# Residual add for half of one in-place tile moved from an accumulating DMA to a GpSimd add against a re-loaded copy of x, with a shared scratch buffer, a new load order and re-ordered stores

A Trainium2 kernel in raw Bass, reviewed for correctness before it was run.

## The reference

~~~python
import numpy as np
import jax
import jax.numpy as jnp
def _softmax(x, axis=-1):
    return jax.nn.softmax(x, axis=axis)
def _gelu(x):
    return jax.nn.gelu(x, approximate=True)
def _silu(x):
    return jax.nn.silu(x)
def _sigmoid(x):
    return jax.nn.sigmoid(x)
def _layernorm(x, axis=-1, eps=1e-5):
    m = jnp.mean(x, axis=axis, keepdims=True)
    v = jnp.var(x, axis=axis, keepdims=True)
    return (x - m) / jnp.sqrt(v + eps)
def _scatter_add(tgt, idx, src, axis=0):
    return tgt.at[idx].add(src)
def _segment_sum(src, seg, n):
    return jax.ops.segment_sum(src, seg, n)
kernel_name = 'mk_conv_preact_d1_conv_nchw512_abde29'
def setup_inputs(seed: int = 0):
    np.random.seed(seed)
    _w = jnp.asarray
    def _rec_inputs():
        import jax
        import jax.numpy as jnp
        _gk = jax.random.key(seed)
        x = -8.268e-05 + 0.9999 * jax.random.normal(jax.random.fold_in(_gk, 1), (32, 512, 56, 56), jnp.float32)
        return x
    x = _rec_inputs()
    def _L0_conv_setup():
        import jax, jax.numpy as jnp
        import numpy as np
        B, C, H, W = (32, 512, 56, 56)
        key = jax.random.key(seed)
        k1, k2, k3 = jax.random.split(key, 3)
        x = jax.random.normal(k1, (B, C, H, W), dtype=jnp.float32)
        scale = 1.0 / np.sqrt(C)
        W1 = jax.random.normal(k2, (C, C), dtype=jnp.float32) * scale
        W3 = jax.random.normal(k3, (C, C), dtype=jnp.float32) * scale
        return {'x': x, 'W1': W1, 'W3': W3}
    _L0_conv_all = _L0_conv_setup()
    _L0_conv_in = {k: v for k, v in _L0_conv_all.items() if k in ('W1', 'W3', )}
    del _L0_conv_all
    return {
        "x": x,
        "L0_conv_W1": _L0_conv_in["W1"],
        "L0_conv_W3": _L0_conv_in["W3"],
    }
def reference(x, L0_conv_W1, L0_conv_W3):
    import jax
    import jax.numpy as jnp
    def _L0_conv_ref(x, W1, W3):
        import jax, jax.numpy as jnp
        import numpy as np
        B, C, H, W = (32, 512, 56, 56)
        x = jax.nn.relu(x)
        avg_region = jnp.mean(x, axis=(2, 3), keepdims=True)
        peak_region = jnp.max(x, axis=(2, 3), keepdims=True)
        x = jnp.where(peak_region - avg_region < 0.5, 0.0, x)
        cmax = jnp.max(x, axis=1, keepdims=True)
        cmean = jnp.mean(x, axis=1, keepdims=True)
        bb = 1.0 - jnp.exp(-jnp.abs(cmax - cmean))
        x = bb * x
        x_max = jnp.max(x, axis=(2, 3), keepdims=True)
        pooled = jnp.mean(x, axis=(2, 3))
        control1 = jax.nn.sigmoid(pooled @ W1.T)[:, :, None, None]
        control3 = jax.nn.relu(pooled @ W3.T)
        control3 = jnp.where(control3 < 1.0, 1.2, control3)[:, :, None, None]
        thres = control1 * control3 * x_max
        return jnp.where(x < thres, 0.0, x)
    def _gn(v, G=32, eps=1e-5):
        B_, C_, H_, W_ = v.shape
        g = v.reshape(B_, G, C_ // G, H_, W_)
        m = jnp.mean(g, axis=(2, 3, 4), keepdims=True)
        s = jnp.var(g, axis=(2, 3, 4), keepdims=True)
        return ((g - m) / jnp.sqrt(s + eps)).reshape(v.shape)
    def _ln_c(v, eps=1e-6):
        m = jnp.mean(v, axis=1, keepdims=True)
        s = jnp.var(v, axis=1, keepdims=True)
        return (v - m) / jnp.sqrt(s + eps)
    def _ln_t(v, eps=1e-5):
        m = jnp.mean(v, axis=-1, keepdims=True)
        s = jnp.var(v, axis=-1, keepdims=True)
        return (v - m) / jnp.sqrt(s + eps)
    def _to_tokens(v):
        B_, C_, H_, W_ = v.shape
        return v.reshape(B_, C_, H_ * W_).transpose(0, 2, 1)
    def _from_tokens(t, like):
        B_, C_, H_, W_ = like.shape
        return t.transpose(0, 2, 1).reshape(B_, C_, H_, W_)
    x = x + _L0_conv_ref(_gn(x), L0_conv_W1, L0_conv_W3)
    return x
_drawn_inputs = setup_inputs
def setup_inputs(seed=0):
    import zlib
    import numpy as np
    out = dict(_drawn_inputs(seed))
    spreads = {}
    factors = {'L0_conv_W3': 7.162}
    for name, (base, spread) in spreads.items():
        noise = np.random.default_rng([zlib.crc32(name.encode()), seed]).standard_normal(out[name].shape)
        drawn = base * np.exp(spread * noise) if base else spread * noise
        out[name] = jnp.asarray(drawn.astype(out[name].dtype))
    for name, factor in factors.items():
        out[name] = (out[name] * factor).astype(out[name].dtype)
    return out
~~~

## The kernel before

This version passed the check below.

~~~python
from contextlib import ExitStack
import concourse.bass as bass
from concourse import mybir
F32 = mybir.dt.float32
FP8 = mybir.dt.float8e4
I32 = mybir.dt.int32
ALU = mybir.AluOpType
ACT = mybir.ActivationFunctionType
AX = mybir.AxisListType
P = 128
GROUPS = 32
GN_EPS = 1e-5
PEAK_MARGIN = 0.5
CONTROL_FLOOR = 1.0
CONTROL_DEFAULT = 1.2
SUBSET = 96
XCHUNK = 448
FOLD = 224
MEAN_ROW = 512
XR = 3
IN_PLACE = (0, 1)
KEPT_X = (2, 3)
LOAD_ORDER = (2, 0, 1, 3)
RELU_ORDER = (0, 1, 2, 3)
KEEP_ORDER = (0, 1, 2, 3)
class Steps:
    def __init__(self, eng, sem):
        self.eng, self.sem, self.done = eng, sem, 0
    def step(self, ins):
        self.done += 1
        ins.then_inc(self.sem, 1)
    def wait(self, back=0):
        if self.done > back:
            self.eng.wait_ge(self.sem, self.done - back)
def gated_sparsifier(nc, x, w1, w3, out):
    B, C, H, W = x.shape
    HW = H * W
    T = C // P
    HALF = HW // 2
    PER_GROUP = C // GROUPS
    NBLK = -(-HW // P)
    LAST_W = HW - P * (NBLK - 1)
    NT = -(-NBLK // 2)
    NX = HW // XCHUNK
    NM = -(-HW // MEAN_ROW)
    MEAN_COLS = MEAN_ROW // P
    GROUP_T = (0, 3, 6, 9, NT)
    NG = len(GROUP_T) - 1
    GBLK = [min(2 * t, NBLK) for t in GROUP_T]
    GPIX = [min(P * b, HW) for b in GBLK]
    GMAX = max(GPIX[g + 1] - GPIX[g] for g in range(NG))
    SUMS = ((0, 2), (2, 3), (3, 4))
    NS = len(SUMS)
    PIECES = ((0, HALF // 2), (HALF // 2, HALF), (HALF, HW))
    assert T == 4 and NBLK == 25 and LAST_W == 64 and NX * XCHUNK == HW and NM == 7 and GMAX == 832
    x_tiles = x.rearrange("b (t p) h w -> b p t (h w)", p=P)
    out_tiles = out.rearrange("b (t p) h w -> b p t (h w)", p=P)
    with ExitStack() as ctx:
        def sb(name, shape, dt=F32):
            return ctx.enter_context(nc.sbuf_tensor(name, shape, dt))
        def ps(name, shape):
            return ctx.enter_context(nc.psum_tensor(name, shape, F32))
        def sem(name):
            return ctx.enter_context(nc.semaphore(name))
        xs = sb("xs", [P, XR, T, HW])
        rs = sb("rs", [P, 2, len(KEPT_X), HW])
        wt = sb("wt", [P, 2, T, C])
        junk = sb("junk", [P, HW], FP8)
        rows = sb("rows", [P, C])
        control_sb = rows[:, :]
        mean_rows = rows[:, 0:MEAN_ROW]
        ident = sb("ident", [P, P])
        group_avg = sb("group_avg", [P, P])
        group_pick = sb("group_pick", [P, P])
        group_of = sb("group_of", [P, 8])
        row_group = sb("row_group", [P, 8])
        row_tile = sb("row_tile", [P, T])
        sel = sb("sel", [P, T, 32])
        chan_avg = sb("chan_avg", [P, 63])
        row_pick = sb("row_pick", [P, NM])
        ones = sb("ones", [P, 1])
        half_neg = sb("half_neg", [P, T])
        squares = sb("squares", [P, T + 2])
        row_sum = sb("row_sum", [P, 1])
        row_mean = sb("row_mean", [P, T])
        gst = sb("gst", [P, 2, T])
        gsq = sb("gsq", [P, T])
        gvar = sb("gvar", [P, T])
        geps = sb("geps", [P, T])
        rstd = sb("rstd", [P, T])
        shift = sb("shift", [P, T])
        tile_sum = sb("tile_sum", [P, T])
        warm = sb("warm", [P, 1])
        rsum = sb("rsum", [P, T])
        peak = sb("peak", [P, T])
        margin = sb("margin", [P, T])
        fails = sb("fails", [P, T])
        flag = sb("flag", [1, 1], I32)
        fold = sb("fold", [P, 2, FOLD])
        neg_mean = sb("neg_mean", [P, T])
        fkeep = sb("fkeep", [P, T])
        max_and_mean = sb("max_and_mean", [P, NM * MEAN_COLS, 2])
        diff = sb("diff", [P, NBLK])
        absd = sb("absd", [P, NBLK])
        bb = sb("bb", [P, NBLK])
        ymax_parts = sb("ymax_parts", [P, T, NG])
        ymax = sb("ymax", [P, T])
        pooled = sb("pooled", [P, T, NS])
        logits = sb("logits", [P, 2 * T])
        exp_neg = sb("exp_neg", [P, T])
        den = sb("den", [P, T])
        control1 = sb("control1", [P, T])
        c3_high = sb("c3_high", [P, T])
        c3_low = sb("c3_low", [P, T])
        control3 = sb("control3", [P, T])
        control = sb("control", [P, T])
        thres = sb("thres", [P, T])
        ps_turn = ps("ps_turn", [P, 2, 2, 512])
        ps_gate = ps("ps_gate", [P, 2, 1024])
        small0 = ps_gate[:, 0, GMAX:1024]
        small1 = ps_gate[:, 1, GMAX:1024]
        ps_mean_rows = ps_gate[:, 0, 512:512 + MEAN_ROW]
        ps_count = small0[0:1, P:P + 1]
        ps_group = small1[:, 0:2 * T].rearrange("p (a t) -> p a t", t=T)
        ps_rows_turned = ps_gate[:, 1, 512:512 + C]
        ps_logit_parts = ps_rows_turned.rearrange("p (o k m r) -> p m o k r", o=T, k=2, m=2)[:, :, :, :, 0:NS]
        ps_means = small0[:, P + 4:P + 4 + NM * MEAN_COLS].rearrange("p (i j) -> p i j", j=NM)
        mean_in_place = max_and_mean[:, :, :].rearrange("p (j i) c -> p i j c", i=MEAN_COLS)[:, :, :, 1]
        ps_rowsum = ps_gate[:, 1, 0:XCHUNK]
        ps_control_rows = ps_gate[:, 0, 0:C]
        ps_tile_sums = [ps_turn[:, n // 2, n % 2, 0:XCHUNK] for n in range(T)]
        x_loaded = [[[sem(f"x_loaded_{p}_{t}_{h}") for h in range(2)] for t in range(T)] for p in range(XR)]
        x_stored = [[[sem(f"x_stored_{p}_{t}_{h}") for h in range(2)] for t in range(T)] for p in range(XR)]
        x_added = [[[sem(f"x_added_{p}_{t}_{h}") for h in range(2)] for t in range(len(IN_PLACE))]
                   for p in range(XR)]
        w_loaded = [sem("w1_loaded"), sem("w3_loaded")]
        pool_const = sem("pool_const")
        ident_ready = sem("ident_ready")
        const_step = sem("const_step")
        consts_ready = sem("consts_ready")
        w_turned = sem("w_turned")
        wt_ready = sem("wt_ready")
        act_step = sem("act_step")
        dve_step = sem("dve_step")
        pool_step = sem("pool_step")
        mask_step = sem("mask_step")
        sx_summed = sem("sx_summed")
        first_tile_summed = sem("first_tile_summed")
        first_sum_ready = sem("first_sum_ready")
        first_mean_ready = sem("first_mean_ready")
        first_group_sums = sem("first_group_sums")
        first_group_copied = sem("first_group_copied")
        first_affine_ready = sem("first_affine_ready")
        out_added = [[sem(f"out_added_{t}_{h}") for h in range(2)] for t in range(len(IN_PLACE))]
        x_in_out = [[sem(f"x_in_out_{t}_{h}") for h in range(2)] for t in range(len(IN_PLACE))]
        squared = sem("squared")
        row_mean_ready = sem("row_mean_ready")
        group_sums = sem("group_sums")
        group_copied = sem("group_copied")
        affine_ready = sem("affine_ready")
        relu_done = sem("relu_done")
        fails_ready = sem("fails_ready")
        count_ready = sem("count_ready")
        flag_ready = sem("flag_ready")
        r_final = sem("r_final")
        t_filled = sem("t_filled")
        t_read = sem("t_read")
        mean_rows_mm = sem("mean_rows_mm")
        mean_rows_copied = sem("mean_rows_copied")
        means_mm = sem("means_mm")
        means_ready = sem("means_ready")
        diffed = sem("diffed")
        bb_ready = sem("bb_ready")
        bb_rows = sem("bb_rows")
        gated = sem("gated")
        pooled_ready = sem("pooled_ready")
        control_rows = sem("control_rows")
        control_copied = sem("control_copied")
        logits_mm = sem("logits_mm")
        logits_ready = sem("logits_ready")
        exp_neg_ready = sem("exp_neg_ready")
        kept = sem("kept")
        added = sem("added")
        added_last = sem("added_last")
        def x_tile(s, t):
            return xs[:, s % XR, t, :]
        def r_tile(s, t):
            if t in IN_PLACE:
                return x_tile(s, t)
            return rs[:, s % 2, t - KEPT_X[0], :]
        def half(tile, h):
            return tile[:, HALF * h:HALF * (h + 1)]
        def dram_half(tiles, s, t, h):
            return tiles[s:s + 1, :, t, HALF * h:HALF * (h + 1)].rearrange("b p f -> (b p) f")
        def wait_loaded(eng, s, t):
            for h in range(2):
                eng.wait_ge(x_loaded[s % XR][t][h], 16 * (s // XR + 1))
        def gpix(tile, g, upto=None):
            return tile[:, GPIX[g]:GPIX[g + 1 if upto is None else upto]]
        block = ctx.enter_context(nc.Block())
        @block.sync
        def _(sp):
            def load(s, t, h):
                if s >= XR:
                    sp.wait_ge(x_stored[s % XR][t][h], 16 * (s // XR))
                sp.dma_start(half(x_tile(s, t), h), dram_half(x_tiles, s, t, h)
                             ).then_inc(x_loaded[s % XR][t][h], 16)
            def store(s, t, h):
                if s == B - 1:
                    sp.wait_ge(added_last, 2 * (t - KEPT_X[0]) + h + 1)
                elif t in IN_PLACE:
                    sp.wait_ge(x_added[s % XR][t][h], 16 * (s // XR + 1))
                else:
                    sp.wait_ge(added, 4 * s + 2 * (t - KEPT_X[0]) + h + 1)
                sp.dma_start(dram_half(out_tiles, s, t, h), half(x_tile(s, t), h)
                             ).then_inc(x_stored[s % XR][t][h], 16)
            for t in LOAD_ORDER:
                for h in range(2):
                    load(0, t, h)
            for m, w in enumerate((w1, w3)):
                sp.dma_start(rs[:, 1, m, 0:T * C].rearrange("p (k c) -> p k c", k=T),
                             w.rearrange("(k p) c -> p k c", p=P)).then_inc(w_loaded[m], 16)
            for s in range(1, XR):
                for t in LOAD_ORDER:
                    for h in range(2):
                        load(s, t, h)
            for s in range(B - 1):
                nxt = s + XR
                def reload(t, h):
                    if nxt < B:
                        load(nxt, t, h)
                    elif nxt == B and t in IN_PLACE:
                        sp.dma_start(dram_half(out_tiles, B - 1, t, h), dram_half(x_tiles, B - 1, t, h)
                                     ).then_inc(x_in_out[t][h], 16)
                store(s, 2, 0)
                store(s, 0, 0)
                store(s, 0, 1)
                store(s, 2, 1)
                store(s, 1, 0)
                store(s, 1, 1)
                reload(2, 0)
                store(s, 3, 0)
                reload(0, 0)
                reload(0, 1)
                reload(2, 1)
                store(s, 3, 1)
                reload(1, 0)
                reload(1, 1)
                reload(3, 0)
                reload(3, 1)
            for t in KEPT_X:
                for h in range(2):
                    store(B - 1, t, h)
            for p in range(XR):
                for t in range(T):
                    for h in range(2):
                        if p == (B - 1) % XR and t in IN_PLACE:
                            sp.wait_ge(x_stored[p][t][h], 16 * ((B - 1 - p) // XR))
                            sp.wait_ge(out_added[t][h], 16)
                        else:
                            sp.wait_ge(x_stored[p][t][h], 16 * ((B - 1 - p) // XR + 1))
        @block.tensor
        def _(pe):
            def turn(s, i):
                n = NT * s + i
                if n >= 2:
                    pe.wait_ge(t_read, n - 1)
                for b in range(2 * i, min(2 * i + 2, NBLK)):
                    w = min(P, HW - P * b)
                    for t in range(T):
                        mm = pe.transpose(ps_turn[0:w, n % 2, b - 2 * i, P * t:P * (t + 1)],
                                          r_tile(s, t)[:, P * b:P * b + w], ident[:, :])
                mm.then_inc(t_filled, 1)
            def mean_rows_of(s):
                if s > 0:
                    pe.wait_ge(gated, T * (NG * s - 1))
                for n in range(T * NM):
                    t, j, k = n // NM, n % NM, n % 4
                    w = min(MEAN_ROW, HW - MEAN_ROW * j)
                    mm = pe.matmul(ps_mean_rows[32 * k:32 * k + 32, 0:w], chan_avg[:, 31 - j:63 - j],
                                   r_tile(s, t)[:, MEAN_ROW * j:MEAN_ROW * j + w], start=(n < 4),
                                   stop=(n >= T * NM - 4), skip_group_check=True, tile_position=(0, 32 * k))
                mm.then_inc(mean_rows_mm, 1)
            def turn_means(s):
                pe.wait_ge(mean_rows_copied, s + 1)
                for i in range(MEAN_COLS):
                    mm = pe.matmul(ps_means[:, i, :], mean_rows[:, P * i:P * (i + 1)], row_pick[:, :],
                                   start=True, stop=True)
                mm.then_inc(means_mm, 1)
            def spread(s, g):
                n = NG * s + g
                if n >= 2:
                    pe.wait_ge(gated, T * (n - 1))
                pe.wait_ge(bb_ready, n + 1)
                for b in range(GBLK[g], GBLK[g + 1]):
                    w = min(P, HW - P * b)
                    first = P * (b - GBLK[g])
                    mm = pe.matmul(ps_gate[:, g % 2, first:first + w], bb[0:w, b:b + 1].to_broadcast([w, P]),
                                   ident[0:w, 0:w], start=True, stop=True)
                mm.then_inc(bb_rows, 1)
            def keep_clock(s, n):
                pe.wait_ge(t_read, NT * s + NT - 1)
                for _ in range(n):
                    pe.matmul(ps_turn[:, NT * (s + 1) % 2, 0, :], ident[:, :], wt[:, 0, 0, :], start=True,
                              stop=True, skip_group_check=True)
            def sum_x(s, tiles):
                if s > 1:
                    pe.wait_ge(gated, NG * T * (s - 1))
                for n in tiles:
                    t = LOAD_ORDER[n]
                    wait_loaded(pe, s, t)
                    for c in range(NX):
                        q = NX * n + c
                        k = q % 4
                        mm = pe.matmul(ps_rowsum[32 * k:32 * k + 32, :], sel[:, t, :],
                                       x_tile(s, t)[:, XCHUNK * c:XCHUNK * (c + 1)],
                                       start=(q < 4), stop=(q >= NX * T - 4),
                                       skip_group_check=True, tile_position=(0, 32 * k))
                if n == T - 1:
                    mm.then_inc(sx_summed, 1)
            def first_tile_sum(n):
                t = LOAD_ORDER[n]
                wait_loaded(pe, 0, t)
                for c in range(NX):
                    k = c % 4
                    mm = pe.matmul(ps_tile_sums[n][32 * k:32 * k + 32, :], sel[:, t, :],
                                   x_tile(0, t)[:, XCHUNK * c:XCHUNK * (c + 1)], start=(c < 4), stop=(c >= NX - 4),
                                   skip_group_check=True, tile_position=(0, 32 * k))
                mm.then_inc(first_tile_summed, 1)
            def first_group_stats(n):
                t = LOAD_ORDER[n]
                pe.wait_ge(first_mean_ready, n + 1)
                if n > 0:
                    pe.wait_ge(first_group_copied, n)
                pe.matmul(ps_group[:, 0, t:t + 1], group_pick[:, :], row_mean[:, t:t + 1], start=True, stop=True)
                pe.wait_ge(squared, n + 3)
                mm = pe.matmul(ps_group[:, 1, t:t + 1], group_avg[:, :], squares[:, t:t + 1], start=True,
                               stop=(n > 0), skip_group_check=True)
                if n == 0:
                    for part in range(2):
                        mm = pe.matmul(ps_group[:, 1, t:t + 1], group_avg[:, :], squares[:, T + part:T + part + 1],
                                       start=False, stop=(part == 1), skip_group_check=True)
                mm.then_inc(first_group_sums, 1)
            def group_stats(s):
                pe.wait_ge(row_mean_ready, s)
                if s > 1:
                    pe.wait_ge(logits_ready, s - 1)
                pe.matmul(ps_group[:, 0, :], group_pick[:, :], row_mean[:, :], start=True, stop=True)
                pe.wait_ge(squared, (T + 2) * (s + 1))
                first = LOAD_ORDER[0]
                pe.matmul(ps_group[:, 1, :], group_avg[:, :], squares[:, 0:T], start=True, stop=False,
                          skip_group_check=True)
                for part in range(2):
                    mm = pe.matmul(ps_group[:, 1, first:first + 1], group_avg[:, :],
                                   squares[:, T + part:T + part + 1], start=False, stop=(part == 1),
                                   skip_group_check=True)
                mm.then_inc(group_sums, 1)
            def count_fails(s):
                pe.wait_ge(fails_ready, s + 1)
                for t in range(T):
                    mm = pe.matmul(ps_count, fails[:, t:t + 1], ones[:, :], start=(t == 0), stop=(t == T - 1))
                mm.then_inc(count_ready, 1)
            def control_products(s, products):
                for k in products:
                    pe.wait_ge(pooled_ready, NS * T * s + T * (NS - 1) + k + 1)
                    for m in range(2):
                        first = 32 * (m + 2 * (k % 2))
                        mm = pe.matmul(ps_control_rows[first:first + NS, :], pooled[:, k, :], wt[:, m, k, :],
                                       start=(k < 2), stop=(k >= T - 2), skip_group_check=True,
                                       tile_position=(0, first))
                if k == T - 1:
                    mm.then_inc(control_rows, 1)
            def control_logits(s):
                pe.wait_ge(control_copied, s + 1)
                for o in range(T):
                    mm = pe.transpose(ps_rows_turned[:, P * o:P * (o + 1)], control_sb[:, P * o:P * (o + 1)],
                                      ident[:, :])
                mm.then_inc(logits_mm, 1)
            pe.wait_ge(consts_ready, 1)
            pe.wait_ge(ident_ready, 1)
            first_tile_sum(0)
            for n in range(1, T):
                first_tile_sum(n)
                first_group_stats(n - 1)
            first_group_stats(T - 1)
            for m in range(2):
                pe.wait_ge(w_loaded[m], 16)
                for k in range(T):
                    n = T * m + k
                    if n < 4:
                        pe.wait_ge(first_sum_ready, n + 1)
                    else:
                        pe.wait_ge(wt_ready, n - 3)
                    for c in range(T):
                        mm = pe.transpose(ps_turn[:, n // 2 % 2, n % 2, P * c:P * (c + 1)],
                                          rs[:, 1, m, C * c + P * k:C * c + P * (k + 1)], ident[:, :])
                    mm.then_inc(w_turned, 1)
            pe.wait_ge(wt_ready, 2 * T)
            count_fails(0)
            for s in range(B):
                pe.wait_ge(r_final, s + 1)
                turn(s, 0)
                turn(s, 1)
                if s > 0:
                    control_products(s - 1, range(T))
                turn(s, 2)
                if s > 0:
                    control_logits(s - 1)
                mean_rows_of(s)
                if s + 1 < B:
                    sum_x(s + 1, range(0, 2))
                turn_means(s)
                if s + 1 < B:
                    sum_x(s + 1, range(2, T))
                turn(s, 3)
                if s + 1 < B:
                    group_stats(s + 1)
                turn(s, 4)
                turn(s, 5)
                turn(s, 6)
                spread(s, 0)
                turn(s, 7)
                turn(s, 8)
                spread(s, 1)
                turn(s, 9)
                turn(s, 10)
                turn(s, 11)
                turn(s, 12)
                spread(s, 2)
                keep_clock(s, 3)
                spread(s, 3)
                if s + 1 < B:
                    count_fails(s + 1)
                    keep_clock(s, 2)
                else:
                    keep_clock(s, 6)
            control_products(B - 1, range(T))
            control_logits(B - 1)
        @block.scalar
        def _(act):
            steps = Steps(act, act_step)
            junk_step = Steps(act, squared)
            def square(s, t, cols, part):
                junk_step.wait()
                junk_step.step(act.activation(junk[:, cols], x_tile(s, t)[:, cols], ACT.Square,
                                              scale=float(HW) ** -0.5, accum_out=squares[:, part:part + 1],
                                              saturate=False))
            def square_piece(s, part):
                t = LOAD_ORDER[0]
                act.wait_ge(x_loaded[s % XR][t][part // 2], 16 * (s // XR + 1))
                square(s, t, slice(*PIECES[part]), T + part if part < 2 else t)
            def square_tile(s, n):
                t = LOAD_ORDER[n]
                wait_loaded(act, s, t)
                square(s, t, slice(0, HW), t)
            def row_means(s):
                act.wait_ge(sx_summed, s)
                junk_step.wait()
                steps.step(act.activation(junk[:, 0:XCHUNK], ps_rowsum, ACT.Identity,
                                          scale=-1.0 / (PER_GROUP * HW), accum_out=row_sum[:, :],
                                          saturate=False))
                steps.wait()
                act.activation(row_mean[:, :], row_tile[:, :], ACT.Identity, scale=row_sum[:, :]
                               ).then_inc(row_mean_ready, 1)
            def copy_group(s):
                act.wait_ge(group_sums, s)
                act.activation(gst[:, :, :], ps_group, ACT.Identity).then_inc(group_copied, 1)
            def relu(s, t):
                if s == 0:
                    act.wait_ge(first_affine_ready, LOAD_ORDER.index(t) + 1)
                else:
                    act.wait_ge(affine_ready, s)
                if t in KEPT_X and s == 1:
                    act.wait_ge(w_turned, 2 * T)
                if t in KEPT_X and s >= 2:
                    act.wait_ge(added, 4 * (s - 2) + 2 * (t - KEPT_X[0]) + 2)
                act.activation(r_tile(s, t), x_tile(s, t), ACT.Relu, bias=shift[:, t:t + 1],
                               scale=rstd[:, t:t + 1], accum_out=rsum[:, t:t + 1]).then_inc(relu_done, 1)
            def copy_mean_rows(s):
                act.wait_ge(mean_rows_mm, s + 1)
                act.activation(mean_rows[:, :], ps_mean_rows, ACT.Identity).then_inc(mean_rows_copied, 1)
            def copy_means(s):
                act.wait_ge(means_mm, s + 1)
                act.activation(mean_in_place, ps_means, ACT.Identity, scale=-1.0).then_inc(means_ready, 1)
            def gate_values(s, g):
                c = slice(GBLK[g], GBLK[g + 1])
                act.wait_ge(diffed, NG * s + g + 1)
                steps.step(act.activation(absd[:, c], diff[:, c], ACT.Abs))
                steps.wait()
                steps.step(act.activation(absd[:, c], absd[:, c], ACT.Exp, scale=-1.0))
                steps.wait()
                act.activation(bb[:, c], absd[:, c], ACT.Identity, scale=-1.0, bias=ones[:, :]
                               ).then_inc(bb_ready, 1)
            def pool_sum(s, j, t):
                a, b = SUMS[j]
                act.wait_ge(gated, NG * T * s + T * (b - 1) + t + 1)
                y = gpix(r_tile(s, t), a, b)
                act.activation(y, y, ACT.Identity, accum_out=pooled[:, t, j:j + 1]).then_inc(pooled_ready, 1)
            def copy_control(s):
                act.wait_ge(control_rows, s + 1)
                act.activation(control_sb, ps_control_rows, ACT.Identity).then_inc(control_copied, 1)
            def control_exp(s):
                act.wait_ge(logits_ready, s + 1)
                act.activation(exp_neg[:, :], logits[:, 0:T], ACT.Exp, scale=-1.0).then_inc(exp_neg_ready, 1)
            act.wait_ge(ident_ready, 1)
            act.activation(warm[:, :], ident[:, 0:1], ACT.Square)
            act.wait_ge(consts_ready, 1)
            for part in range(3):
                square_piece(0, part)
            square_tile(0, 1)
            relu(0, LOAD_ORDER[0])
            square_tile(0, 2)
            relu(0, LOAD_ORDER[1])
            square_tile(0, 3)
            relu(0, LOAD_ORDER[2])
            relu(0, LOAD_ORDER[3])
            for s in range(B):
                has_next = s + 1 < B
                if has_next:
                    square_piece(s + 1, 0)
                if s > 0:
                    copy_control(s - 1)
                if has_next:
                    square_piece(s + 1, 1)
                if s > 0:
                    control_exp(s - 1)
                if has_next:
                    square_piece(s + 1, 2)
                    square_tile(s + 1, 1)
                    square_tile(s + 1, 2)
                copy_mean_rows(s)
                if has_next:
                    square_tile(s + 1, 3)
                copy_means(s)
                if has_next:
                    row_means(s + 1)
                gate_values(s, 0)
                if has_next:
                    copy_group(s + 1)
                    relu(s + 1, RELU_ORDER[0])
                gate_values(s, 1)
                if has_next:
                    relu(s + 1, RELU_ORDER[1])
                    relu(s + 1, RELU_ORDER[2])
                gate_values(s, 2)
                pool_sum(s, 0, 0)
                pool_sum(s, 0, 1)
                if has_next:
                    relu(s + 1, RELU_ORDER[3])
                gate_values(s, 3)
                pool_sum(s, 0, 2)
                pool_sum(s, 0, 3)
                for j in range(1, NS):
                    for t in range(T):
                        pool_sum(s, j, t)
            copy_control(B - 1)
            control_exp(B - 1)
        @block.vector
        def _(dve):
            steps = Steps(dve, dve_step)
            consts = Steps(dve, const_step)
            def first_mean(n):
                t = LOAD_ORDER[n]
                dve.wait_ge(first_tile_summed, n + 1)
                dve.tensor_reduce(tile_sum[:, n:n + 1], ps_tile_sums[n], AX.X, ALU.add).then_inc(first_sum_ready, 1)
                dve.wait_ge(first_sum_ready, n + 1)
                dve.tensor_scalar(row_mean[:, t:t + 1], tile_sum[:, n:n + 1], -1.0 / (PER_GROUP * HW), None, ALU.mult
                                  ).then_inc(first_mean_ready, 1)
            def first_group_copy(n):
                t = LOAD_ORDER[n]
                dve.wait_ge(first_group_sums, n + 1)
                dve.tensor_copy(gst[:, :, t:t + 1], ps_group[:, :, t:t + 1]).then_inc(first_group_copied, 1)
            dve.memset(chan_avg[:, :], 0.0)
            dve.memset(ones[:, :], 1.0)
            dve.memset(max_and_mean[:, :, :], 0.0)
            dve.memset(ps_gate[:, 0, :], 0.0)
            dve.memset(half_neg[:, :], -0.5)
            consts.step(dve.memset(sel[:, :, :], 0.0))
            consts.wait()
            dve.memset(chan_avg[:, 31:32], 1.0 / C)
            dve.wait_ge(ident_ready, 1)
            dve.tensor_reduce(row_tile[:, :], ident[:, :].rearrange("p (k t g) -> p t k g", k=4, t=T), AX.XY,
                              ALU.add)
            dve.tensor_reduce(row_pick[:, :], ident[:, :].rearrange("p (k r) -> p r k", k=4)[:, 0:NM, :], AX.X,
                              ALU.add)
            dve.tensor_reduce(row_group[:, :], ident[:, :].rearrange("p (a g) -> p g a", g=8), AX.X, ALU.add)
            consts.step(dve.tensor_reduce(group_of[:, :], ident[:, :].rearrange("p (g c) -> p g c", g=8), AX.X,
                                          ALU.add))
            consts.wait()
            for t in range(T):
                dve.tensor_copy(sel[:, t, 8 * t:8 * (t + 1)], group_of[:, :])
            for g in range(8):
                dve.tensor_copy(group_pick[:, PER_GROUP * g:PER_GROUP * (g + 1)],
                                row_group[:, g:g + 1].to_broadcast([P, PER_GROUP]))
                ins = dve.tensor_scalar(group_avg[:, PER_GROUP * g:PER_GROUP * (g + 1)],
                                        group_of[:, g:g + 1].to_broadcast([P, PER_GROUP]), 1.0 / PER_GROUP, None,
                                        ALU.mult)
            ins.then_inc(consts_ready, 1)
            first_mean(0)
            for n in range(1, T):
                first_mean(n)
                first_group_copy(n - 1)
            first_group_copy(T - 1)
            for n in range(2 * T):
                dve.wait_ge(w_turned, n + 1)
                dve.tensor_scalar(wt[:, n // T, n % T, :], ps_turn[:, n // 2 % 2, n % 2, :], 1.0 / HW, None,
                                  ALU.mult).then_inc(wt_ready, 1)
            def peaks(s):
                dve.wait_ge(relu_done, T * (s + 1))
                a, b = IN_PLACE[0], KEPT_X[0]
                dve.tensor_reduce(peak[:, a:b], xs[:, s % XR, a:b, 0:SUBSET], AX.X, ALU.max)
                steps.step(dve.tensor_reduce(peak[:, b:T], rs[:, s % 2, :, 0:SUBSET], AX.X, ALU.max))
            def margins(s):
                steps.wait()
                steps.step(dve.scalar_tensor_tensor(margin[:, :], rsum[:, :], -1.0 / HW, peak[:, :],
                                                    ALU.mult, ALU.add))
            def find_fails(s):
                steps.wait()
                dve.tensor_scalar(fails[:, :], margin[:, :], PEAK_MARGIN, None, ALU.is_lt
                                  ).then_inc(fails_ready, 1)
            def read_count(s):
                dve.wait_ge(count_ready, s + 1)
                if s > 0:
                    dve.wait_ge(r_final, s)
                dve.tensor_copy(flag[:, :], ps_count).then_inc(flag_ready, 1)
            def block_max(s, i):
                n = NT * s + i
                dve.wait_ge(t_filled, n + 1)
                if i < NT - 1:
                    ins = dve.tensor_reduce(max_and_mean[:, 2 * i:2 * i + 2, 0], ps_turn[:, n % 2, :, :], AX.X, ALU.max)
                else:
                    ins = dve.tensor_reduce(max_and_mean[0:LAST_W, 2 * i:2 * i + 1, 0], ps_turn[0:LAST_W, n % 2, 0:1, :],
                                            AX.X, ALU.max)
                ins.then_inc(t_read, 1)
            def differ(s, g):
                c = slice(GBLK[g], GBLK[g + 1])
                dve.wait_ge(t_read, NT * s + GROUP_T[g + 1])
                dve.wait_ge(means_ready, s + 1)
                dve.tensor_reduce(diff[:, c], max_and_mean[:, c, :], AX.X, ALU.add).then_inc(diffed, 1)
            def gate(s, g, t):
                if t == 0:
                    dve.wait_ge(bb_rows, NG * s + g + 1)
                y = gpix(r_tile(s, t), g)
                n = GPIX[g + 1] - GPIX[g]
                dve.tensor_tensor_reduce(out=y, in0=y, in1=ps_gate[:, g % 2, 0:n], scale=1.0, scalar=0.0,
                                         op0=ALU.mult, op1=ALU.max, accum_out=ymax_parts[:, t, g:g + 1]
                                         ).then_inc(gated, 1)
            def top(s):
                dve.wait_ge(gated, NG * T * (s + 1))
                steps.step(dve.tensor_reduce(ymax[:, :], ymax_parts[:, :, :], AX.X, ALU.max))
            def control_sums(s):
                dve.wait_ge(logits_mm, s + 1)
                dve.tensor_reduce(logits[:, :].rearrange("p (m o) -> p m o", m=2), ps_logit_parts, AX.XY, ALU.add
                                  ).then_inc(logits_ready, 1)
                dve.wait_ge(logits_ready, s + 1)
                dve.scalar_tensor_tensor(c3_high[:, :], logits[:, T:2 * T], CONTROL_FLOOR,
                                         logits[:, T:2 * T], ALU.is_ge, ALU.mult)
                steps.step(dve.tensor_scalar(c3_low[:, :], logits[:, T:2 * T], CONTROL_FLOOR, CONTROL_DEFAULT,
                                             ALU.is_lt, ALU.mult))
            def threshold(s):
                steps.wait()
                steps.step(dve.tensor_tensor(control3[:, :], c3_high[:, :], c3_low[:, :], ALU.add))
                dve.wait_ge(exp_neg_ready, s + 1)
                steps.step(dve.tensor_scalar(den[:, :], exp_neg[:, :], 1.0, None, ALU.add))
                steps.wait(back=1)
                steps.step(dve.tensor_tensor(control[:, :], control3[:, :], ymax[:, :], ALU.mult))
                steps.wait(back=1)
                steps.step(dve.reciprocal(control1[:, :], den[:, :]))
                steps.wait()
                steps.step(dve.tensor_tensor(thres[:, :], control[:, :], control1[:, :], ALU.mult))
            def keep_tile(s, t):
                r = r_tile(s, t)
                dve.scalar_tensor_tensor(r, r, thres[:, t:t + 1], r, ALU.is_ge, ALU.mult).then_inc(kept, 1)
            peaks(0)
            margins(0)
            find_fails(0)
            read_count(0)
            for s in range(B):
                block_max(s, 0)
                block_max(s, 1)
                block_max(s, 2)
                if s > 0:
                    control_sums(s - 1)
                    threshold(s - 1)
                if s > 0:
                    steps.wait()
                    for t in KEEP_ORDER[0:3]:
                        keep_tile(s - 1, t)
                differ(s, 0)
                if s > 0:
                    keep_tile(s - 1, KEEP_ORDER[3])
                for i in range(3, 6):
                    block_max(s, i)
                differ(s, 1)
                for i in range(3):
                    block_max(s, 6 + i)
                    gate(s, 0, i)
                gate(s, 0, 3)
                differ(s, 2)
                for i in range(4):
                    block_max(s, 9 + i)
                    gate(s, 1, i)
                differ(s, 3)
                nxt = s + 1
                for t in range(T):
                    gate(s, 2, t)
                if nxt < B:
                    peaks(nxt)
                    margins(nxt)
                    find_fails(nxt)
                gate(s, 3, 0)
                if nxt < B:
                    read_count(nxt)
                for t in range(1, T):
                    gate(s, 3, t)
                top(s)
            last = B - 1
            control_sums(last)
            threshold(last)
            steps.wait()
            for t in IN_PLACE:
                keep_tile(last, t)
            for t in KEPT_X:
                keep_tile(last, t)
                dve.wait_ge(kept, T * last + t + 1)
                for h in range(2):
                    o = half(x_tile(last, t), h)
                    dve.tensor_tensor(o, o, half(r_tile(last, t), h), ALU.add).then_inc(added_last, 1)
        @block.gpsimd
        def _(pool):
            steps = Steps(pool, pool_step)
            masks = Steps(pool, mask_step)
            pool.memset(ident[:, :], 0.0).then_inc(pool_const, 1)
            pool.wait_ge(pool_const, 1)
            pool.affine_select(out=ident[:, :], in_=ident[:, :], compare_op=ALU.not_equal, fill=1.0, base=0,
                               pattern=[[-1, P]], channel_multiplier=1).then_inc(ident_ready, 1)
            pool.wait_ge(consts_ready, 1)
            def first_affine(n):
                t = LOAD_ORDER[n]
                c = slice(t, t + 1)
                pool.wait_ge(first_group_copied, n + 1)
                steps.step(pool.tensor_tensor(gsq[:, c], gst[:, 0, c], gst[:, 0, c], ALU.mult))
                steps.wait()
                steps.step(pool.tensor_tensor(gvar[:, c], gst[:, 1, c], gsq[:, c], ALU.subtract))
                steps.wait()
                steps.step(pool.tensor_scalar(geps[:, c], gvar[:, c], 0.0, GN_EPS, ALU.max, ALU.add))
                steps.wait()
                steps.step(pool.tensor_tensor(rstd[:, c], geps[:, c], half_neg[:, c], ALU.pow))
                steps.wait()
                pool.tensor_tensor(shift[:, c], gst[:, 0, c], rstd[:, c], ALU.mult).then_inc(first_affine_ready, 1)
            def affine(s):
                pool.wait_ge(group_copied, s)
                steps.step(pool.tensor_tensor(gsq[:, :], gst[:, 0, :], gst[:, 0, :], ALU.mult))
                steps.wait()
                steps.step(pool.tensor_tensor(gvar[:, :], gst[:, 1, :], gsq[:, :], ALU.subtract))
                steps.wait()
                steps.step(pool.tensor_scalar(geps[:, :], gvar[:, :], 0.0, GN_EPS, ALU.max, ALU.add))
                steps.wait()
                steps.step(pool.tensor_tensor(rstd[:, :], geps[:, :], half_neg[:, :], ALU.pow))
                steps.wait()
                pool.tensor_tensor(shift[:, :], gst[:, 0, :], rstd[:, :], ALU.mult).then_inc(affine_ready, 1)
            def any_peak(s, t):
                r = r_tile(s, t)
                for c in range(HW // FOLD):
                    masks.wait()
                    masks.step(pool.tensor_scalar(fold[:, c % 2, :], r[:, FOLD * c:FOLD * (c + 1)], neg_mean[:, t:t + 1],
                                                  PEAK_MARGIN, ALU.add, ALU.is_ge))
                    if c > 0:
                        masks.wait()
                        masks.step(pool.tensor_tensor(fold[:, c % 2, :], fold[:, 0, :], fold[:, 1, :], ALU.add))
                total = fold[:, (HW // FOLD - 1) % 2, :]
                a = FOLD
                while a > 1:
                    b = a - a // 2
                    masks.wait()
                    masks.step(pool.tensor_tensor(total[:, 0:a // 2], total[:, 0:a // 2], total[:, b:a], ALU.add))
                    a = b
                masks.wait()
                masks.step(pool.tensor_scalar(fkeep[:, t:t + 1], total[:, 0:1], 0.5, None, ALU.is_ge))
            def mask_channels(s):
                masks.step(pool.tensor_scalar(neg_mean[:, :], rsum[:, :], -1.0 / HW, None, ALU.mult))
                for t in range(T):
                    any_peak(s, t)
                masks.wait()
                for t in range(T):
                    masks.step(pool.tensor_scalar(r_tile(s, t), r_tile(s, t), fkeep[:, t:t + 1], None, ALU.mult))
                masks.wait()
                pool.sem_inc(r_final, 1)
            def settle_channels(s):
                pool.wait_ge(flag_ready, s + 1)
                open_channels = pool.value_load(flag[0:1, 0:1], min_val=0, max_val=C)
                done = masks.done
                with pool.If(open_channels > 0):
                    mask_channels(s)
                with pool.Else():
                    pool.sem_inc(mask_step, masks.done - done)
                    pool.sem_inc(r_final, 1)
            for n in range(T):
                first_affine(n)
            settle_channels(0)
            for s in range(B):
                if s > 0:
                    for t in IN_PLACE:
                        pool.wait_ge(kept, T * (s - 1) + KEEP_ORDER.index(t) + 1)
                        for h in range(2):
                            pool.dma_start(half(x_tile(s - 1, t), h), dram_half(x_tiles, s - 1, t, h),
                                           accum_op=ALU.add).then_inc(x_added[(s - 1) % XR][t][h], 16)
                if s + 1 < B:
                    affine(s + 1)
                if s > 0:
                    pool.wait_ge(kept, T * s)
                    for t in KEPT_X:
                        for h in range(2):
                            o = half(x_tile(s - 1, t), h)
                            pool.tensor_tensor(o, o, half(r_tile(s - 1, t), h), ALU.add).then_inc(added, 1)
                if s + 1 < B:
                    settle_channels(s + 1)
            for t in IN_PLACE:
                pool.wait_ge(kept, T * (B - 1) + t + 1)
                for h in range(2):
                    pool.wait_ge(x_in_out[t][h], 16)
                    pool.dma_start(dram_half(out_tiles, B - 1, t, h), half(x_tile(B - 1, t), h),
                                   accum_op=ALU.add).then_inc(out_added[t][h], 16)
_INS = ["x", "L0_conv_W1", "L0_conv_W3"]
def kernel(**inputs):
    import numpy as np
    import concourse.bacc as bacc
    from concourse.bass_utils import run_bass_kernel_spmd
    nc = bacc.Bacc("TRN2", target_bir_lowering=False, num_devices=1, dynamic_dma_scratch_size=1024)
    arrays, args = {}, []
    for name in _INS:
        a = np.ascontiguousarray(inputs[name])
        arrays[f"in_{name}"] = a
        args.append(nc.dram_tensor(f"in_{name}", a.shape, mybir.dt.from_np(a.dtype), kind="ExternalInput").ap())
    shape = inputs["x"].shape
    args.append(nc.dram_tensor("out_0", shape, F32, kind="ExternalOutput").ap())
    gated_sparsifier(nc, *args)
    r = run_bass_kernel_spmd(nc, [arrays], core_ids=[0])
    return r.results[0]["out_0"]
~~~

## The change

The change takes the first half of tile 1 off the accumulating DMA. The sync queue re-reads that half of x into a [128, 1568] scratch buffer, and GpSimd adds it to the gated result with an ordinary tensor_tensor before the store. To pay for the space, the fp8 dump area of the squares and the row buffer of the means and control products become views of the same scratch, and FOLD shrinks from 224 to 56. Semaphores hand the scratch from ScalarE and TensorE to the re-load once per sample and back after the add, and the loads and stores are re-ordered so that this half comes last.

~~~diff
--- before.py
+++ after.py
@@ -14,14 +14,15 @@
 CONTROL_FLOOR = 1.0
 CONTROL_DEFAULT = 1.2
 SUBSET = 96
 XCHUNK = 448
-FOLD = 224
+FOLD = 56
 MEAN_ROW = 512
 XR = 3
 IN_PLACE = (0, 1)
 KEPT_X = (2, 3)
-LOAD_ORDER = (2, 0, 1, 3)
+AGAIN = 1
+LOAD_ORDER = (2, 0, 3, 1)
 RELU_ORDER = (0, 1, 2, 3)
 KEEP_ORDER = (0, 1, 2, 3)
 class Steps:
     def __init__(self, eng, sem):
@@ -64,10 +65,11 @@
             return ctx.enter_context(nc.semaphore(name))
         xs = sb("xs", [P, XR, T, HW])
         rs = sb("rs", [P, 2, len(KEPT_X), HW])
         wt = sb("wt", [P, 2, T, C])
-        junk = sb("junk", [P, HW], FP8)
-        rows = sb("rows", [P, C])
+        scratch = sb("scratch", [P, HALF])
+        junk = scratch[:, 0:HW // 4].bitcast(FP8)
+        rows = scratch[:, HALF - C:HALF]
         control_sb = rows[:, :]
         mean_rows = rows[:, 0:MEAN_ROW]
         ident = sb("ident", [P, P])
         group_avg = sb("group_avg", [P, P])
@@ -132,8 +134,10 @@
         x_loaded = [[[sem(f"x_loaded_{p}_{t}_{h}") for h in range(2)] for t in range(T)] for p in range(XR)]
         x_stored = [[[sem(f"x_stored_{p}_{t}_{h}") for h in range(2)] for t in range(T)] for p in range(XR)]
         x_added = [[[sem(f"x_added_{p}_{t}_{h}") for h in range(2)] for t in range(len(IN_PLACE))]
                    for p in range(XR)]
+        x_again = sem("x_again")
+        again_added = sem("again_added")
         w_loaded = [sem("w1_loaded"), sem("w3_loaded")]
         pool_const = sem("pool_const")
         ident_ready = sem("ident_ready")
         const_step = sem("const_step")
@@ -207,8 +211,10 @@
                              ).then_inc(x_loaded[s % XR][t][h], 16)
             def store(s, t, h):
                 if s == B - 1:
                     sp.wait_ge(added_last, 2 * (t - KEPT_X[0]) + h + 1)
+                elif t == AGAIN and h == 0:
+                    sp.wait_ge(again_added, s + 1)
                 elif t in IN_PLACE:
                     sp.wait_ge(x_added[s % XR][t][h], 16 * (s // XR + 1))
                 else:
                     sp.wait_ge(added, 4 * s + 2 * (t - KEPT_X[0]) + h + 1)
@@ -231,24 +237,28 @@
                         load(nxt, t, h)
                     elif nxt == B and t in IN_PLACE:
                         sp.dma_start(dram_half(out_tiles, B - 1, t, h), dram_half(x_tiles, B - 1, t, h)
                                      ).then_inc(x_in_out[t][h], 16)
+                sp.wait_ge(means_ready, s + 2)
+                if s + 2 < B:
+                    sp.wait_ge(row_mean_ready, s + 3)
+                sp.dma_start(scratch[:, :], dram_half(x_tiles, s, AGAIN, 0)).then_inc(x_again, 16)
                 store(s, 2, 0)
                 store(s, 0, 0)
                 store(s, 0, 1)
                 store(s, 2, 1)
-                store(s, 1, 0)
                 store(s, 1, 1)
                 reload(2, 0)
                 store(s, 3, 0)
                 reload(0, 0)
                 reload(0, 1)
                 reload(2, 1)
                 store(s, 3, 1)
-                reload(1, 0)
                 reload(1, 1)
+                store(s, 1, 0)
                 reload(3, 0)
                 reload(3, 1)
+                reload(1, 0)
             for t in KEPT_X:
                 for h in range(2):
                     store(B - 1, t, h)
             for p in range(XR):
@@ -515,8 +525,10 @@
             relu(0, LOAD_ORDER[2])
             relu(0, LOAD_ORDER[3])
             for s in range(B):
                 has_next = s + 1 < B
+                if s > 1:
+                    act.wait_ge(again_added, s - 1)
                 if has_next:
                     square_piece(s + 1, 0)
                 if s > 0:
                     copy_control(s - 1)
@@ -552,8 +564,9 @@
                 pool_sum(s, 0, 3)
                 for j in range(1, NS):
                     for t in range(T):
                         pool_sum(s, j, t)
+            act.wait_ge(again_added, B - 1)
             copy_control(B - 1)
             control_exp(B - 1)
         @block.vector
         def _(dve):
@@ -801,9 +814,9 @@
             for s in range(B):
                 if s > 0:
                     for t in IN_PLACE:
                         pool.wait_ge(kept, T * (s - 1) + KEEP_ORDER.index(t) + 1)
-                        for h in range(2):
+                        for h in range(1 if t == AGAIN else 0, 2):
                             pool.dma_start(half(x_tile(s - 1, t), h), dram_half(x_tiles, s - 1, t, h),
                                            accum_op=ALU.add).then_inc(x_added[(s - 1) % XR][t][h], 16)
                 if s + 1 < B:
                     affine(s + 1)
@@ -812,8 +825,11 @@
                     for t in KEPT_X:
                         for h in range(2):
                             o = half(x_tile(s - 1, t), h)
                             pool.tensor_tensor(o, o, half(r_tile(s - 1, t), h), ALU.add).then_inc(added, 1)
+                    o = half(x_tile(s - 1, AGAIN), 0)
+                    pool.wait_ge(x_again, 16 * s)
+                    pool.tensor_tensor(o, o, scratch[:, :], ALU.add).then_inc(again_added, 1)
                 if s + 1 < B:
                     settle_channels(s + 1)
             for t in IN_PLACE:
                 pool.wait_ge(kept, T * (B - 1) + t + 1)
~~~

## The check

The check is the build for the chip, then a run in the instruction-level simulator with its race detector on. The run must end, and the outputs must be finite and agree with the reference within bounds. The ways it can end:

A. it passes
B. a data race: two accesses to the same memory (SBUF, PSUM or DRAM) that nothing orders, a PSUM bank conflict among them
C. a semaphore race: a wait that different increments can meet, or an increment or clear that is not ordered with a wait and can change what the wait sees
D. deadlock or hang: instructions wait on each other for ever, whether the build finds the cycle, the simulator stops, or the run times out
E. NaN or inf turns up in an output or on the way
F. wrong values: finite, but they differ from the reference by more than the check allows
G. a read of memory that was never written or still holds another tile's data, or an access out of bounds
H. the build refuses the kernel: no space, an operand or instruction that the hardware rules do not allow, or a check of the builder such as low-precision accumulation
I. the chip stops the program with an error

## The review, before the run

**Scratch hand-over, the new core.** Its writers are ScalarE (`junk` from the squares and `row_means`, `rows` from `copy_control` and `copy_mean_rows`) and the re-load DMA. TensorE reads `rows`, and GpSimd reads the whole buffer.

Before re-loading for sample s, sync waits twice: `sp.wait_ge(means_ready, s + 2)` and, if s + 2 < B, `sp.wait_ge(row_mean_ready, s + 3)`.

- `means_ready`: `copy_means(k)` runs for k = 0..31, so the count after sample k is k + 1. The value s + 2 is reached in ScalarE trip s + 1, which is correct. It also covers TensorE's reads of `control_sb` and `mean_rows`, because `turn_means` follows `control_logits` in TensorE's order.
- `row_mean_ready`: the only increment is in `row_means`, called as `row_means(s + 1)` for samples 1..31. Sample 0 goes through `first_mean_ready` instead. The count after `row_means(k)` is therefore k, as `group_stats` confirms with `pe.wait_ge(row_mean_ready, s)`. The last junk write of trip s + 1 is `row_means(s + 2)`, which gives s + 2, not s + 3.

Trace s = 0:
- Sync needs `row_mean_ready >= 3`. ScalarE trips 0 and 1 bring it to 2.
- ScalarE trip 2 opens with `act.wait_ge(again_added, s - 1)`, which asks for 1.
- GpSimd trip 1 gives that increment only after `pool.wait_ge(x_again, 16 * s)`, which asks for 16.
- Only the DMA behind sync's wait raises `x_again`.

That is a closed cycle of sync, ScalarE and GpSimd.

A second path closes it as well. `row_means(3)` needs `sx_summed` 3, hence sample 3 in SBUF. Its loads are the `reload` calls after this same wait in sync's own stream.

The total also fails. At s = 29 the guard 31 < 32 holds and the wait asks for 32, while the kernel makes only 31 increments.

Nothing stops the machine from reaching this state. GpSimd trip 1 issues `affine(2)` and the `added` steps before its blocked wait, so ScalarE finishes trip 1 and stops at trip 2.

**Other checks, found safe.**
- Overlap of views: `junk` covers fp32 columns 0..783 (3136 fp8 bytes) and `rows` covers 1056..1567. They are disjoint. Nobody reads `junk`, so its unwritten bytes do not matter.
- Return of scratch: ScalarE's wait at the head of trip s, and `act.wait_ge(again_added, B - 1)` before the last `copy_control`, keep it from overwriting scratch that GpSimd still reads.
- SBUF: xs 150528, rs 50176 and wt 16384 bytes are unchanged. The old junk, rows and fold took 6976 bytes; scratch and fold now take 6720.
- FOLD = 56: 56 chunks, last slot 55 % 2 = 1. The halving 56, 28, 14, 7, 4, 2, 1 sums every element. A masked sample takes 477 `mask_step` increments, and `Else` computes the same number from `masks.done - done`.
- LOAD_ORDER: sums, squares, `first_affine` and the first ReLUs index it by position consistently. Tile 2 stays first.
- Stores: `store(s, 1, 0)` waits `again_added >= s + 1`, and `reload(1, 0)` comes after it, behind `x_stored`. The accumulating DMA skips only h = 0 of tile 1, so x is added once per half. The last sample keeps its old path.
- Numerics: the same fp32 add, on another engine.
- Races: samples 0 and 1 run as before apart from tile order, and the new DMA is never issued, so no new conflict arises before the stall.
- Build: the `bitcast` of a scratch slice to fp8 keeps the byte count; only a small doubt remains.

Least trust: `sp.wait_ge(row_mean_ready, s + 3)`. A count that starts at sample 1 is treated like one that starts at sample 0.

A 2%, B 2%, C 1%, D 92%, E 0.5%, F 0.5%, G 0.5%, H 1%, I 0.5%.

Forecast: D.

## The result

The version deadlocked.

~~~text
DeadlockException: Deadlock detected!
simulate(): machine quiescent with 18 timeline(s) still parked — deadlock:
  core 0 I-12665: parked on SemWait { wait: SyncWait { sync_type: semaphore, id: 199, ant_name: Some("t_filled"), wait_mode: sem_ge_imm, wait_value: Some(27), wait_reg: None }, receive_overhead_ns: 7 }
  core 0 I-12667: parked on DeviceAcquire { device: Engine { engine: DVE, component: WAIT_STAGE }, role: OTHER, parts: DeviceParts { mask: 65535, mode: 0 } }
  core 0 I-12669: parked on DeviceAcquire { device: Engine { engine: DVE, component: WAIT_STAGE }, role: OTHER, parts: DeviceParts { mask: 65535, mode: 0 } }
  core 0 I-12671: parked on DeviceAcquire { device: Engine { engine: DVE, component: WAIT_STAGE }, role: OTHER, parts: DeviceParts { mask: 65535, mode: 0 } }
  core 0 I-12673: parked on DeviceAcquire { device: Engine { engine: DVE, component: WAIT_STAGE }, role: OTHER, parts: DeviceParts { mask: 65535, mode: 0 } }
  core 0 I-12674: parked on DeviceAcquire { device: Engine { engine: DVE, component: WAIT_STAGE }, role: OTHER, parts: DeviceParts { mask: 65535, mode: 0 } }
  core 0 I-12676: parked on DeviceAcquire { device: Engine { engine: DVE, component: WAIT_STAGE }, role: OTHER, parts: DeviceParts { mask: 65535, mode: 0 } }
  core 0 I-12678: parked on DeviceAcquire { device: Engine { engine: DVE, component: WAIT_STAGE }, role: OTHER, parts: DeviceParts { mask: 65535, mode: 0 } }
  core 0 I-12680: parked on DeviceAcquire { device: Engine { engine: DVE, component: WAIT_STAGE }, role: OTHER, parts: DeviceParts { mask: 65535, mode: 0 } }
  core 0 I-12687: parked on DeviceAcquire { device: Engine { engine: DVE, component: ISSUE_QUEUE }, role: OTHER, parts: DeviceParts { mask: 65535, mode: 0 } }
  core 0 I-17395: parked on SemWait { wait: SyncWait { sync_type: semaphore, id: 160, ant_name: Some("x_again"), wait_mode: sem_ge_imm, wait_value: Some(16), wait_reg: None }, receive_overhead_ns: 35 }
  core 0 I-17398: parked on DeviceAcquire { device: Engine { engine: Pool, component: WAIT_STAGE }, role: OTHER, parts: DeviceParts { mask: 65535, mode: 0 } }
  core 0 I-1765: parked on SemWait { wait: SyncWait { sync_type: semaphore, id: 198, ant_name: Some("r_final"), wait_mode: sem_ge_imm, wait_value: Some(3), wait_reg: None }, receive_overhead_ns: 12 }
  core 0 I-80: parked on SemWait { wait: SyncWait { sync_type: semaphore, id: 190, ant_name: Some("row_mean_ready"), wait_mode: sem_ge_imm, wait_value: Some(3), wait_reg: None }, receive_overhead_ns: 0 }
  core 0 I-9604: parked
~~~

## The repair

A later version passed the same check. Against the failing version:

~~~diff
--- before.py
+++ after.py
@@ -240,7 +240,7 @@
                                      ).then_inc(x_in_out[t][h], 16)
                 sp.wait_ge(means_ready, s + 2)
                 if s + 2 < B:
-                    sp.wait_ge(row_mean_ready, s + 3)
+                    sp.wait_ge(row_mean_ready, s + 2)
                 sp.dma_start(scratch[:, :], dram_half(x_tiles, s, AGAIN, 0)).then_inc(x_again, 16)
                 store(s, 2, 0)
                 store(s, 0, 0)
~~~

## Why

**The fault.** It is one wait value in sync's store loop:

`sp.wait_ge(row_mean_ready, s + 3)`

The wait should let the re-load write `scratch` only after the last `junk` write of ScalarE trip s + 1. That write is in `row_means(s + 2)`.

`row_mean_ready` has a single increment, at the end of `row_means(k)`, which runs for k = 1 to 31. Sample 0 takes its mean through `first_mean_ready`. The count after `row_means(k)` is therefore k, and the needed value is s + 2. The line asks for s + 3, the mark left by `row_means(s + 3)` in ScalarE trip s + 2.

`means_ready` does start at sample 0, so `s + 2` is right on the line above.

**How it locks, at s = 0.** The positions in code order are:

- Sync passes `means_ready >= 2` and waits for `row_mean_ready >= 3`. Its DMA, with `.then_inc(x_again, 16)`, comes after. The tool prints I-80 on `row_mean_ready`, value 3.
- GpSimd in trip 1 waits at `pool.wait_ge(x_again, 16 * s)`, value 16. After it come the `again_added` increment and `settle_channels(2)`, which gives `r_final` 3. The tool prints I-17395 on `x_again`, value 16.
- TensorE at the head of trip 2 waits for `r_final` 3, printed as I-1765. After it come `turn(2, 0)` and `sum_x(3, ...)`.
- VectorE at `block_max(2, 0)` has n = 13 * 2 = 26 and waits for `t_filled` 27, printed as I-12665.
- ScalarE at the head of trip 2 waits for `again_added` 1. `row_means(3)` comes later in that trip.

Three cycles follow. Sync needs `row_means(3)`, which lies behind ScalarE's `again_added` wait, which needs GpSimd, which needs sync's DMA. Separately, `row_means(3)` needs `sx_summed` 3 from `sum_x(3)`, which lies behind TensorE's `r_final` wait, which needs GpSimd, which needs sync. VectorE only hangs off TensorE.

Sample 3 is also loaded by sync after the blocked wait, and `sum_x(3)` needs it, which closes the third cycle. Even without a cycle, s = 29 would ask for 32 of 31 increments.

**The repair.** Its one line changes `s + 3` to `s + 2`, and nothing else in the change is touched.

At s = 0 it needs `row_means(2)` in ScalarE trip 1. That trip needs neither the re-load nor `again_added`. At s = 29 it needs 31, the last count there is.

It is a cure. The increment follows `steps.wait()` on the activation that writes `junk`, and no later instruction of trip s + 1 writes `scratch`. ScalarE's next write waits at `act.wait_ge(again_added, s - 1)` at the head of the next trip or, after the last trip, at `act.wait_ge(again_added, B - 1)`. The repaired version passed with the race detector on.

**Not settled.** The list is cut at I-9604, and 15 of the 18 parked timelines appear. ScalarE's wait is therefore known from the code, not from the tool. The second cycle rests on three printed waits and does not need it.

## On a chip

Yes: the waits are in the engines' own instruction streams and no increment can meet them, so the kernel would hang on a chip and end as an execution timeout. This rests on the code and on the Trainium skill's page "Debugging Trainium Hangs", which lists unsatisfiable semaphore waits as a usual cause of kernel hangs; no chip run is shown.

## The review in hindsight

The review named the fault and its letter. The deciding step was counting the increments of `row_mean_ready` from its only producer: "The count after `row_means(k)` is therefore k", checked against `pe.wait_ge(row_mean_ready, s)` in `group_stats`. It then placed sync, ScalarE and GpSimd in code order at s = 0. It also showed that trip 1 runs far enough to reach the stall.

The account is not complete. It does not follow the blocked GpSimd to `settle_channels(2)` and so to TensorE's `r_final` wait. That is the cycle the printed part of the message shows most directly. The forecast did not depend on it.

## What to carry to other kernels

When a new wait is put on an existing semaphore, count that semaphore's increments from its producer, beginning with the first sample that raises it. Two semaphores raised once per sample can differ by one if the first sample takes another path. Check the wait at its first trip, at a middle trip where guards such as `if s > 1` are on, and at its last: the first two can show that the producer sits behind something the waiter has yet to issue, and the last can show that the total is never reached.
